# A change to a kernel

A Trainium2 kernel in Tile. Each change is traced through the code before it is run; then its result is given, and at the end why.

## The inputs

From the reference program:

~~~python
kernel_name = 'mk_adaln_ffn_d2_seqx_r4_e2e80c'
~~~

The reference program's inputs, by name, type and shape:

~~~text
x: float32 [32, 64, 1024]
cond_512: float32 [32, 128]
L0_cond_weights: float32 [4, 64, 64, 3]
L0_cond_biases: float32 [4, 64]
L0_cond_mod_w: float32 [4, 64, 128]
L0_cond_mod_b: float32 [4, 64]
L0_ffn_A: float32 [64, 16, 1024]
L0_ffn_B: float32 [64, 1024, 16]
L0_ffn_Wr: float32 [64, 1024]
L1_cond_weights: float32 [4, 64, 64, 3]
L1_cond_biases: float32 [4, 64]
L1_cond_mod_w: float32 [4, 64, 128]
L1_cond_mod_b: float32 [4, 64]
L1_ffn_qweight: int32 [128, 1024]
L1_ffn_scales: float32 [1024, 1]
L1_ffn_zeros: float32 [1024, 1]
L1_ffn_bias: float32 [1024]
~~~

## The kernel

This version passes the check below. Parts that the changes do not touch are left out, as marked.

~~~python
from contextlib import ExitStack, nullcontext
import concourse.bass as bass
import concourse.tile as tile
from concourse import mybir
from concourse.masks import make_identity
from concourse._compat import with_exitstack
F32 = mybir.dt.float32
I32 = mybir.dt.int32
F32R = mybir.dt.float32r
AF = mybir.ActivationFunctionType
ALU = mybir.AluOpType
AX = mybir.AxisListType
P = 128
C = 64
NL = 4
KT = 3
B = 32
NP = B // 2
L = 1024
HL = L // 2
HQ = HL // 2 + 1
NC = L // P
H = 512
E = 64
R = 16
TOPK = 16
PACK = 8
QW = L + 2
QC = QW // 3
SCALING = 2.0
EPS = 1e-8 * C * KT
LOW = -3.0e38
NT = 7
NB = 9
CHUNKS = ((0, 18), (18, 41), (41, 64))
AW = E + E * R
BITS = 12
RADIX = float(1 << BITS)
YD, YO, YE = HQ, 3 * HQ, 4 * HQ + 1
XD, XE, Y, FW = L + 4, 3 * HQ - 1, YE + 4 * P, 8 * P
O_XE = 2 * XD
O_Y = O_XE + 2 * XE
O_FW = O_Y + 2 * Y
CV = O_FW + 2 * FW
@with_exitstack
def adaln_ffn_kernel(ctx: ExitStack, tc: tile.TileContext, t, out: bass.AP):
    nc = tc.nc
    PS = bass.MemoryType.PSUM
    const = ctx.enter_context(tc.tile_pool(name="const", bufs=1))
    dram = ctx.enter_context(tc.tile_pool(name="dram", bufs=1, space=bass.MemoryType.DRAM))
    wk = ctx.enter_context(tc.tile_pool(name="wk", bufs=2))
    wts = ctx.enter_context(tc.tile_pool(name="wts", bufs=1))
    tok = ctx.enter_context(tc.tile_pool(name="tok", bufs=2))
    tiny = ctx.enter_context(tc.tile_pool(name="tiny", bufs=1))
    cps = ctx.enter_context(tc.tile_pool(name="cps", bufs=3, space=PS))
    mps = ctx.enter_context(tc.tile_pool(name="mps", bufs=1, space=PS))
    fps = ctx.enter_context(tc.tile_pool(name="fps", bufs=4, space=PS))
    halves = [slice(0, C), slice(C, P)]
    def cpst(name):
        return cps.tile([P, H], F32, tag="cps", name=name)
    def mpst(name):
        return mps.tile([P, H], F32, tag="mps", name=name)
    def fpst(name):
        return fps.tile([P, H], F32, tag="fps", name=name)
    ident = const.tile([P, P], F32, name="ident")
    make_identity(nc, ident)
    cv = const.tile([P, CV], F32, name="cv")
    cw = const.tile([P, NL, KT, P], F32, name="cw")
    cu = const.tile([P, KT, P], F32, name="cu")
    tw = const.tile([P, 2, 2, C], F32, name="tw")
    iw = const.tile([P, 6, 2, C], F32, name="iw")
    w3p = const.tile([P, 2, C], F32, name="w3p")
    c0 = const.tile([P, 3, P], F32, name="c0")
    sty0 = const.tile([P, B], F32, name="sty0")
    al0 = const.tile([P, B], F32, name="al0")
    be0 = const.tile([P, B], F32, name="be0")
    al1 = const.tile([P, B], F32, name="al1")
    al2 = const.tile([P, B], F32, name="al2")
    alp = const.tile([P, NL, NP], F32, name="alp")
    bep = const.tile([P, NL, NP], F32, name="bep")
    styp = const.tile([P, NP], F32, name="styp")
    rows = const.tile([B, 2, C], F32, name="rows")
    re = const.tile([P, 2, 2, P], F32, name="re")
    xg = const.tile([P, NP, 2, 8], F32, name="xg")
    eps = const.tile([P, 1], F32, name="eps")
    condT = const.tile([P, B], F32, name="condT")
    x1d = dram.tile([NP, P, 4, L // 4], F32, name="x1d")
    x1e = dram.tile([NP, P, 2, XE], F32, name="x1e")
    hgd = dram.tile([NP, P, L], F32, name="hgd")
    rowd = dram.tile([2, B, 2, C], F32, name="rowd")
    red = dram.tile([2, NP, 2, 2, 2, C], F32, name="red")
    def xdv(n):
        return cv[:, (n % 2) * XD : (n % 2 + 1) * XD]
    def xev(n):
        o = O_XE + (n % 2) * XE
        return cv[:, o : o + XE]
    def yv(n):
        o = O_Y + (n % 2) * Y
        return cv[:, o : o + Y]
    def fwv(n):
        o = O_FW + (n % 2) * FW
        return cv[:, o : o + FW]
    def tokens(tag, name, dt=F32R):
        return tok.tile([P, NC, P], dt, tag=tag, name=name, bufs=1 if tag == "td" else 2)
    def block(k, shape, dt, name):
        return wts.tile(shape, dt, tag=f"w{k}", name=name)
    def high(src, name):
        v = wk.tile([P, H], I32, tag="hi", name=name, bufs=2)[:, : src.shape[1]]
        nc.vector.tensor_scalar(
            v, src.bitcast(I32), BITS, BITS, ALU.logical_shift_right, ALU.logical_shift_left
        )
        return v.bitcast(F32)
    done, tbl, outers = {}, {}, {}
    WHOLE = (0, 1)
    def zeros_once():
        nc.vector.memset(eps, EPS)
        nc.gpsimd.memset(cw.rearrange("p b c d -> p (b c d)"), 0.0)
        nc.gpsimd.memset(cu.rearrange("p c d -> p (c d)"), 0.0)
        for v in (tw, iw):
            nc.gpsimd.memset(v.rearrange("p a b c -> p (a b c)"), 0.0)
        nc.gpsimd.memset(w3p[C:, 1], 0.0)
        nc.gpsimd.memset(re.rearrange("p a b c -> p (a b c)"), 0.0)
        nc.gpsimd.memset(c0.rearrange("p c d -> p (c d)"), 0.0)
    def factors(i, *rooms):
        used = [0 for _ in rooms]
        def tmp(*shape):
            n = 1
            for s in shape:
                n *= s
            k = next(k for k, v in enumerate(rooms) if used[k] + n <= v.shape[1])
            v = rooms[k][:, used[k] : used[k] + n]
            used[k] += n
            if len(shape) == 2:
                v = v.rearrange("p (a b) -> p a b", a=shape[0])
            if len(shape) == 3:
                v = v.rearrange("p (a b c) -> p a b c", a=shape[0], b=shape[1])
            return v
# ... lines 138 to 188 left out
                done["blur"] = nc.gpsimd.tensor_copy(
                    iw[hs, o : o + len(k), o], t0[hs, 1 + k[0] : 2 + k[-1] : 2]
                )
# ... lines 192 to 207 left out
        ps = cpst(f"w2t{i}")
# ... lines 209 to 218 left out
        def bib(l):
            return bi[:, l : l + 1].to_broadcast([P, B])
# ... lines 221 to 232 left out
        for h, hs in enumerate(halves):
# ... lines 234 to 239 left out
            )
        yield
        tm, cst = tmp(B), tmp(B)
        for l, src in ((2, be[:, 1]), (3, tm)):
            ps = mpst(f"cs{i}_{l}")[:, :B]
            for k in range(KT):
                nc.tensor.matmul(ps, cw[:, l, k], src, start=(k == 0), stop=(k == KT - 1))
            dst = tm if l == 2 else cst
            nc.vector.scalar_tensor_tensor(dst, ps, 8.0, al[:, l], ALU.mult, ALU.mult)
            nc.vector.tensor_tensor(dst, dst, be[:, l], ALU.add)
            if l == 2:
                yield
        last_rows(i, 1, cst)
        nc.sync.dma_start(rowd[i], rows)
        yield
    def last_rows(i, k, v):
        ps = mpst(f"rows{i}_{k}")
        nc.tensor.transpose(ps[:B, :C], v[:C], ident[:C, :C])
        nc.scalar.copy(rows[:, k], ps[:B, :C])
        if i == 0:
            ps = fpst(f"rows{i}_{k}b")[:, : 4 * C].rearrange("p (n c) -> p n c", n=4)
            for n in range(4):
                nc.tensor.matmul(
                    ps[:, n],
                    ident[:B, n : n + 1].to_broadcast([B, P]),
                    rows[:, k],
                    start=True,
                    stop=True,
                )
            for p in WHOLE:
                if k == 0:
                    tbl[i, p] = wk.tile([P, 2, 2, C], F32, tag="tbl", name=f"tbl{i}_{p}", bufs=3)
                nc.scalar.copy(tbl[i, p][:, :, k], ps[:, 2 * p : 2 * p + 2])
    def split_weights(raw, w, ks, into, name):
        for k in ks:
            ws = block(k, [P, 3, w], F32R, f"{name}{k}")
            for c in range(0, w, H):
                cs = slice(c, min(c + H, w))
                h = high(raw[k][:, cs], f"{name}h{k}_{c}")
                nc.gpsimd.tensor_tensor(ws[:, 1, cs], raw[k][:, cs], h, ALU.subtract)
                nc.scalar.copy(ws[:, 0, cs], h)
            nc.vector.scalar_tensor_tensor(
                ws[:, 2], ws[:, 1], -RADIX, ws[:, 0], ALU.mult, ALU.add
            )
            into.append(ws)
    def load_a():
        raw = []
        wr = t["wrT"].rearrange("(s q) e -> s q e", q=NC)
        av = t["aT"].rearrange("(s q) f -> s q f", q=NC)
        for n, (a, b) in enumerate(((0, 3), (3, 6), (6, 8))):
            r = block(5 + n, [P, 3, AW], F32, f"araw{n}")
            nc.gpsimd.dma_start(r[:, : b - a, :E], wr[:, a:b])
            nc.gpsimd.dma_start(r[:, : b - a, E:], av[:, a:b])
            raw += [r[:, j] for j in range(b - a)]
        return raw
    def load_b(ks, into):
        for k in ks:
            r = cv[:, k * L : (k + 1) * L]
            nc.sync.dma_start(r, t["bm"][k * P : (k + 1) * P])
            into.append(r)
    def load_q():
        qw = wk.tile([P, L], I32, tag="w4", name="qw", bufs=3)
        nc.sync.dma_start(qw, t["qweight"])
        return qw
    def unpacked(qw):
        wq = []
        for j in range(PACK):
            if j % 3 == 0:
                w = block(j // 3, [P, 3, QW], F32R, f"wq{j}")
            v = w[:, j % 3]
            nc.gpsimd.memset(v[:, 0:1].bitcast(F32), 1.0)
            nc.gpsimd.memset(v[:, 1:2].bitcast(F32), 0.0)
            for c in range(2):
                nib = wk.tile([P, H], I32, tag="hi", name=f"nib{j}_{c}", bufs=2)
# ... lines 314 to 327 left out
    def ends(i, lo, hi, room, behind=()):
# ... lines 329 to 332 left out
        def tmp(w):
            v = room[:, used[0] : used[0] + n * w].rearrange("p (n w) -> p n w", w=w)
            used[0] += n * w
            return v
        def scaled(dst, ps, l):
            a = alp[:, l, lo:hi].unsqueeze(2).to_broadcast([P, n, dst.shape[2]])
            b = bep[:, l, lo:hi].unsqueeze(2).to_broadcast([P, n, dst.shape[2]])
            nc.vector.tensor_tensor(dst, ps, a, ALU.mult)
            eng.tensor_tensor(dst, dst, b, ALU.add)
        def sides(v):
            return v.rearrange("p n (s w) -> p n s w", s=2)
        xe = tmp(14)
# ... lines 345 to 347 left out
        behind = iter(behind)
        def next_behind():
            v = next(behind, None)
            return tc.issue_after(v.ins) if v else nullcontext()
# ... lines 352 to 357 left out
        ps = mpst(f"ye{g}")[:, : n * 10].rearrange("p (n w) -> p n w", w=10)
# ... lines 359 to 367 left out
        ps = mpst(f"ue{g}")[:, : n * 18].rearrange("p (n w) -> p n w", w=18)
# ... lines 369 to 380 left out
        yield
        def blur(dst, v, count):
            m = sides(tmp(2 * count))
            eng.tensor_tensor(dst, v[..., 0:count], v[..., 3 : 3 + count], ALU.add)
            eng.tensor_tensor(m, v[..., 1 : 1 + count], v[..., 2 : 2 + count], ALU.add)
            nc.vector.scalar_tensor_tensor(dst, m, 3.0, dst, ALU.mult, ALU.add)
        ze = tmp(16)
        nc.gpsimd.memset(ze[:, :, 0:1], 0.0)
        nc.gpsimd.memset(ze[:, :, 15:16], 0.0)
        blur(sides(ze[:, :, 1:15]), sides(ue), 7)
        ve = tmp(16)
        nc.gpsimd.memset(ve[:, :, 0:2], 0.0)
        nc.gpsimd.memset(ve[:, :, 14:16], 0.0)
        ps = mpst(f"ve{g}")[:, : n * 12].rearrange("p (n w) -> p n w", w=12)
        for k in range(KT):
            nc.tensor.matmul(
                sides(ps), cw[:, 2, k], sides(ze)[..., k : k + 6], start=(k == 0), stop=(k == KT - 1)
            )
        with next_behind():
            scaled(ve[:, :, 2:14], ps, 2)
        bt = sides(tmp(10))
        blur(bt, sides(ve), 5)
        if i == 1:
            yield
        ps = mpst(f"re{g}")[:, : n * 4].rearrange("p (n w) -> p n w", w=4)
        for k in range(KT):
            nc.tensor.matmul(
                sides(ps), cw[:, 3, k], bt[..., k : k + 3 : 2], start=(k == 0), stop=(k == KT - 1)
            )
        rp = tmp(4)
        with next_behind():
            scaled(rp, ps, 3)
        if i == 1:
            yield
        ps = mpst(f"rt{g}")
        nc.tensor.transpose(ps[: 4 * n, :P], rp.rearrange("p n w -> p (n w)"), ident)
        rt = room[: 4 * n, used[0] : used[0] + P]
        done["re"] = nc.scalar.copy(rt, ps[: 4 * n, :P])
        if lo == 0 and i == 0:
            outers[0] = rt
        for w in range(2):
            nc.sync.dma_start(
                red[i, lo:hi, :, :, 1 - w].rearrange("n s h c -> (n s) h c"),
                rt[w : 4 * n : 2].rearrange("q (h c) -> q h c", h=2),
            )
    def tables(i, p):
        v = tbl[i, p] = wk.tile([P, 2, 2, C], F32, tag="tbl", name=f"tbl{i}_{p}", bufs=3)
        nc.sync.dma_start(
            v.rearrange("p a b c -> p (a b c)"),
            rowd[i, 2 * p : 2 * p + 2].rearrange("a b c -> (a b c)").partition_broadcast(P),
        )
    def outer_outputs(i, p):
        v = re[:, p % 2].rearrange("p h c -> p (h c)")
        for s, row in enumerate((slice(0, 1), slice(P - 1, P))):
            nc.sync.dma_start(v[row], red[i, p, s : s + 1].rearrange("s h v c -> s (h v c)"))
    def composed1(i, p):
        r = wk.tile([P, 2, 2, C], F32, tag="r3", name=f"r3_{i}_{p}", bufs=1)
        for h in range(2):
            n = 2 * p + h
            nc.vector.scalar_tensor_tensor(
                r[:, :, h],
                w3p,
                al2[:, n : n + 1],
                tbl[i, p][:, h, 0].unsqueeze(1).to_broadcast([P, 2, C]),
                ALU.mult,
                ALU.mult,
            )
        ps = (fpst if i == 1 and p > 2 else mpst)(f"g{i}_{p}")
        for k in range(2):
            nc.tensor.matmul(
                ps[:, k * P : (k + 2) * P],
                tw[:, k].rearrange("p a b -> p (a b)"),
                r.rearrange("p a b c -> p (a b c)"),
                start=(k == 0),
                stop=(k == 1),
                skip_group_check=True,
            )
        g = wk.tile([P, 3, 2, C], F32, tag="g", name=f"gs{i}_{p}", bufs=1)
        v = ps[:, : 3 * P].rearrange("p (k h c) -> p k h c", k=3, h=2)
        for h in range(2):
            n = 2 * p + h
            nc.scalar.activation(g[:, :, h], v[:, :, h], AF.Copy, scale=al1[:, n : n + 1])
        return g
    def composed2(i, p, g):
        ps = mpst(f"f{i}_{p}")
# ... lines 466 to 468 left out
        for m, (e, n, k) in enumerate(steps):
            v = gv[:, 0::2] if k == 0 else gv[:, 1:2]
            done["f"] = nc.tensor.matmul(
                pv[:, n : n + 2 - k],
                iw[:, e].rearrange("p a b -> p (a b)"),
                v,
                start=(m == 0),
                stop=(m == len(steps) - 1),
                skip_group_check=True,
            )
        pv = ps.rearrange("p (n h c) -> p n h c", n=4, h=2)
        fw = []
        for h in range(2):
            f = fwv(h)
            once = i == 0 and p == 0
            f8 = f[:, : 8 * C].rearrange("p (k c) -> p k c", c=C)
            nc.scalar.copy(f8[:, 0::2], pv[:, :, h])
            copy = nc.vector.tensor_copy if once else nc.scalar.copy
            copy(f8[:C, 1::2], pv[C:, :, h])
            copy(f8[C:, 1:7:2], pv[:C, 1:, h])
            v = f[:, : 4 * P].rearrange("p (a two b) -> p a two b", two=2, b=P)
            (nc.vector if once else nc.gpsimd).tensor_tensor(
                f[:, 4 * P : 6 * P].rearrange("p (a b) -> p a b", b=P),
                v[:, :, 0],
                v[:, :, 1],
                ALU.add,
            )
            done["sum"] = nc.gpsimd.tensor_tensor(
                f[:, 6 * P :], f[:, : 2 * P], f[:, 2 * P : 4 * P], ALU.add
            )
            fw.append(f)
        return fw
    def clear(i):
        for n in range(2):
            if i == 0:
                nc.gpsimd.memset(xdv(n)[:, 0 : L + 3 : L + 2], 0.0)
            nc.gpsimd.memset(fwv(n)[C:, NT * C : 8 * C], 0.0)
    def clear_y(ys):
        for y in ys:
            nc.gpsimd.memset(y[:, YO : YO + HQ + 1 : HQ], 0.0)
    def load_x(i, n):
        if i == 0:
            xd = xdv(n)
            src = t["x"][n // 2, halves[n % 2], :]
            nc.sync.dma_start(xd[:C, 2 : L + 2], src)
            done["x"] = nc.sync.dma_start(xd[C:, 1 : L + 1], src)
            return xd[:, 2 : L + 3 : 4], xd[:, 0 : L + 1 : 4], xd[:, 4 : L + 1 : 4]
        for f in range(2):
            nc.sync.dma_start(xev(n)[halves[f]], x1e[n // 2, halves[n % 2], f, :])
    def differences(n, mid, before, behind):
        xe = xev(n)
        s = sty0[:, n : n + 1]
        nc.scalar.activation(xe[:, :HQ], mid, AF.Copy, scale=s)
        nc.vector.scalar_tensor_tensor(
            xe[:, 2 * HQ - 1 :], before, s, xe[:, :HQ], ALU.mult, ALU.subtract
        )
        done["xe"] = nc.vector.scalar_tensor_tensor(
            xe[:, HQ : 2 * HQ - 1], behind, s, xe[:, : HQ - 1], ALU.mult, ALU.subtract
        )
    def modulated(n):
        nc.scalar.activation(
            xdv(n)[:, : 3 * P], c0.rearrange("p a b -> p (a b)"), AF.Copy, scale=sty0[:, n : n + 1]
        )
    def first(i, n, y):
        a = al0[:, n : n + 1]
        xe = xev(n)
        w = c0 if i == 0 else xdv(n)[:, : 3 * P].rearrange("p (a b) -> p a b", a=3)
        mid = cpst(f"c{i}_{n}_1")[:, :HQ]
        nc.tensor.matmul(mid, w[:, 1], xe[:, :HQ], start=True, stop=True)
        yt = wk.tile([P, HQ], F32, tag="yt", name=f"yt{i}_{n}", bufs=2)
        nc.scalar.activation(yt, mid, AF.Identity, bias=be0[:, n : n + 1], scale=a)
        yb, yo = y[:, :HQ], y[:, YO : YO + HQ + 1]
        for q, w_, d, o in ((0, HQ, yb, 2 * HQ - 1), (2, HQ - 1, yo[:, 1:HQ], HQ)):
            ps = cpst(f"c{i}_{n}_{q}")[:, :w_]
            done["c"] = nc.tensor.matmul(ps, w[:, q], xe[:, o : o + w_], start=True, stop=True)
            nc.vector.scalar_tensor_tensor(d, ps, a, yt[:, :w_], ALU.mult, ALU.add)
        nc.vector.memset(yb[:C, 0:1], 0.0)
        nc.vector.memset(yb[C:, HQ - 1 : HQ], 0.0)
        d = y[:, YD:YO].rearrange("p (a b) -> p a b", a=2)
        for k in range(2):
            nc.vector.tensor_tensor(d[:, k], yo[:, k : k + HQ], yb, ALU.subtract)
        e = y[:, YE:].rearrange("p (a two b) -> p a two b", a=2, two=2)
        for k in range(2):
            nc.gpsimd.tensor_tensor(
                e[:, :, k], d[:, :, 2 * k : 2 * k + HQ - 2 : 2], d[:, :, 1 : HQ - 1 : 2], ALU.subtract
            )
        return y
    def rest(i, n, y, f):
        p, h = n // 2, n % 2
        whole = i == 0 and p in WHOLE
        key = f"x{i}_{p}"
        if h == 0:
            th = tokens("th", f"th{key}", F32 if whole else F32R)
            toks[key] = [th] if whole else [th, tokens("tl", f"tl{key}")]
        hs = halves[h]
        th = toks[key][0][:, :, hs]
        both = wk.tile([P, 4 * HQ], F32, tag="rt", name=f"rt{i}_{n}", bufs=1)
        def w(k):
            return f[:, k * P : (k + 1) * P]
        d = y[:, YD:YO].rearrange("p (a b) -> p a b", a=2)
        ps = cpst(f"r{i}_{n}_0")
        for j in range(2):
            for k in range(2):
                nc.tensor.matmul(
                    ps[:, j * P : (j + 1) * P],
                    y[:, j + k : j + k + 2 * P - 1 : 2],
# ... lines 575 to 578 left out
        for j in range(2):
            nc.tensor.matmul(
                ps[:, (2 + j) * P : (3 + j) * P],
                d[:, j, 1 : HQ - 1 : 2],
                w(6 + j),
                start=True,
                stop=True,
            )
        m = both[:, H : H + 2 * P]
        done["m"] = nc.vector.tensor_tensor(
            m.rearrange("p (q c) -> p q c", c=C),
            ps[:, 2 * P :].rearrange("p (q c) -> p q c", c=C),
            tbl[i, p][:, h, 1].unsqueeze(1).to_broadcast([P, 4, C]),
            ALU.add,
        )
        nc.vector.tensor_tensor(
            both[:, :H].rearrange("p (i q b) -> p i q b", q=2, i=2),
            ps[:, : 2 * P].rearrange("p (i b) -> p i b", i=2).unsqueeze(2).to_broadcast([P, 2, 2, P]),
            m.rearrange("p (q b) -> p q b", q=2).unsqueeze(1).to_broadcast([P, 2, 2, P]),
            ALU.add,
        )
        ps = (fpst if i == 1 and p > 0 else cpst)(f"r{i}_{n}_1")
        for j in range(4):
            q, k = j % 2, j // 2
            done["r"] = nc.tensor.matmul(
                ps[:, j * P : (j + 1) * P],
                y[:, YE + (2 * q + k) * P : YE + (2 * q + k + 1) * P],
                w(q + 2 * k),
                start=True,
                stop=True,
            )
        def shape(v):
            return v.rearrange("p (k c) -> p k c", c=C)
        if whole:
            done["r0"] = nc.vector.tensor_tensor(th, shape(ps), shape(both[:, :H]), ALU.add)
            return
        nc.vector.tensor_tensor(ps, ps, both[:, :H], ALU.add)
        nc.vector.copy_predicated(
            ps.rearrange("p (j c) -> p j c", j=4)[:, 0::3],
            ident[:, 0 : P : P - 1].bitcast(I32).unsqueeze(2).to_broadcast([P, 2, P]),
            re[:, p % 2, h].unsqueeze(1).to_broadcast([P, 2, P]),
        )
        split(ps, shape, th, toks[key][1][:, :, hs], f"h{i}_{p}_{h}")
        if i == 0 and h == 1:
            scaled_low(toks[key][1])
    def outer(p):
        th = toks[f"x0_{p}"][0]
        for s, row in enumerate((0, P - 1)):
            for v in range(2):
                if p in outers:
                    src = outers[p][4 * p + 2 * s + 1 - v :][:1]
                    src = src.rearrange("a (h c) -> a h c", h=2)
                else:
                    src = red[0, p, s : s + 1, :, v]
                nc.sync.dma_start(
                    th[row : row + 1, (NC - 2) * s + v].rearrange("a (h c) -> a h c", h=2), src
                )
    def split(ps, shape, hi, lo, name):
        h = shape(high(ps, name))
        nc.vector.tensor_tensor(lo, shape(ps), h, ALU.subtract)
        nc.scalar.copy(hi, h)
    def scaled_low(v):
        v = v.rearrange("p a b -> p (a b)")
        nc.scalar.activation(v, v, AF.Copy, scale=RADIX)
    toks = {}
    def crossed(key):
        if key in toks and len(toks[key]) == 2:
            td = tokens("td", f"td{key}")
            done["td"] = nc.gpsimd.tensor_tensor(
                *(v.rearrange("p a b -> p (a b)") for v in (td, *toks[key])), ALU.subtract
            )
            toks[key].append(td)
    def at(k):
        return k ^ 1
    def product(chunk, key, ws, order, limbs, ks=range(NC), first=0, last=NC - 1):
        banks, cols = chunk
        n = len(toks[key])
        for l in limbs:
            if l < n:
                for k in ks:
                    w = ws[k]
                    if n > 1:
                        w = w[:, l]
                    nc.tensor.matmul(
                        banks[l == 2],
                        toks[key][l][:, order(k)],
                        w[:, cols],
                        start=(k == first and l != 1),
                        stop=(k == last and l in (2, min(n, 2) - 1)),
                    )
    Q, D = (0, 1), (2,)
    def layer0(p, ws):
        hs = wk.tile([P, AW], F32, tag="w4", name=f"hs{p}", bufs=3)
        key = f"x0_{p}"
        whole = p in WHOLE
        def joined(col, w, qd):
            dst = hs[:, col : col + w]
            if whole:
                nc.scalar.copy(dst, qd[0])
                return
            nc.scalar.activation(dst, qd[0], AF.Copy, scale=1.0 + 1.0 / RADIX)
            nc.vector.scalar_tensor_tensor(dst, qd[1], -1.0 / RADIX, dst, ALU.mult, ALU.add)
        ga = tiny.tile([P, E], F32, tag="ga", name=f"ga_{p}")
        def gates():
            s0 = hs[:, :E]
            m0 = tiny.tile([P, 8], F32, tag="m0", name=f"m0_{p}")
            m1 = tiny.tile([P, 8], F32, tag="m1", name=f"m1_{p}")
            s1 = tiny.tile([P, E], F32, tag="s1", name=f"s1_{p}")
            s2 = tiny.tile([P, E], F32, tag="s2", name=f"s2_{p}")
# ... lines 688 to 691 left out
            nm = tiny.tile([P, 1], F32, tag="nm", name=f"nm_{p}")
            nc.vector.tensor_scalar_mul(nm, m0[:, 0:1], -1.0)
            ex = tiny.tile([P, E], F32, tag="ex", name=f"ex_{p}")
            nc.scalar.activation(ex, s0, AF.Exp, bias=nm)
            su = tiny.tile([P, 1], F32, tag="su", name=f"su_{p}")
# ... lines 697 to 700 left out
        def gated(c):
            a, b = CHUNKS[c]
            v = hs[:, E + a * R : E + b * R].rearrange("p (e r) -> p e r", r=R)
            g = ga[:, a:b].unsqueeze(2).to_broadcast([P, b - a, R])
            nc.gpsimd.tensor_tensor(v, v, g, ALU.mult)
        def chunk(c):
            a, b = CHUNKS[c]
            w = (b - a) * R + (E if c == 0 else 0)
            col = a * R + (E if c > 0 else 0)
            banks = [fpst(f"h{p}_{c}_{j}")[:, :w] for j in range(1 if whole else 2)]
            return banks, slice(col, col + w)
        def done_with(c, ch):
            product(ch, key, ws, at, D)
            joined(ch[1].start, ch[1].stop - ch[1].start, ch[0])
        if whole:
            three = [chunk(c) for c in range(3)]
            ks = (2, 3, 4, 5, 0, 1, 6, 7) if p == 0 else tuple(range(NC))
            for n, k in enumerate(ks):
                for ch in three:
                    product(ch, key, ws, at, Q, (k,), ks[0], ks[-1])
                if n in (1, 2, 4, 5, 6):
                    yield
            for c, ch in enumerate(three):
                done_with(c, ch)
                if c == 0:
                    gates()
            yield
            for c in range(3):
                gated(c)
            nc.sync.dma_start(hgd[p], hs[:, E:])
            return
        two = []
        for c in range(2):
            two.append(chunk(c))
            product(two[c], key, ws, at, Q)
            yield
        for c in range(2):
            done_with(c, two[c])
# ... lines 739 to 749 left out
    def load_h(p):
        hg = wk.tile([P, L], F32, tag="w4", name=f"hg{p}", bufs=3)
        nc.sync.dma_start(hg, hgd[p])
        return hg
    def turned_h(p, hg):
        whole = p in WHOLE
        key = f"h{p}"
        th = tokens("th", f"th{key}", F32 if whole else F32R)
# ... lines 758 to 766 left out
            def d(v):
                return v[:, ks].rearrange("p a b -> p (a b)")
# ... lines 769 to 775 left out
    def load_residual(p):
        if p in WHOLE:
            v = tokens("tl", f"xres{p}", F32).rearrange("p a b -> p (a b)")
        elif p < NP - 1:
            v = cv[:, O_Y + Y : O_Y + Y + L]
        elif p < NP:
            v = wk.tile([P, L], F32, tag="w4", name="xres", bufs=3)
        else:
            return
        nc.sync.dma_start(v, t["x"][p])
        residual[p] = v
    def layer0b(p, ws):
        whole = p in WHOLE
        key = f"h{p}"
        xres = residual.pop(p)
        x1 = wk.tile([P, L], F32, tag="w4", name=f"x1_{p}", bufs=3)
        x4 = x1.rearrange("p (f j) -> p j f", f=4)
        def banks(c):
            return [fpst(f"o{p}_{c}_{j}") for j in range(1 if whole else 2)]
        def joined(c, qd):
            cs = slice(c * H, (c + 1) * H)
            v = xres[:, cs]
            if not whole:
                nc.vector.scalar_tensor_tensor(v, qd[1], -SCALING / RADIX, v, ALU.mult, ALU.add)
            nc.vector.scalar_tensor_tensor(
                x4[:, c * P : (c + 1) * P],
                qd[0].rearrange("p (j f) -> p j f", f=4),
                SCALING if whole else SCALING * (1.0 + 1.0 / RADIX),
                v.rearrange("p (j f) -> p j f", f=4),
                ALU.mult,
                ALU.add,
            )
# ... lines 808 to 829 left out
        dd = wk.tile([P, 4 * HQ], F32, tag="rt", name=f"dd{p}", bufs=1)
# ... lines 831 to 842 left out
    def load_x1(p):
        if p < NP:
            v = wk.tile([P, L], F32, tag="w4", name=f"xb_{p}", bufs=3)
            nc.sync.dma_start(v, x1d[p].rearrange("p f j -> p (f j)"))
            residual[NP + p] = v
    def with_bias(p, aux):
        if p < NP:
            o = residual[p] = wk.tile([P, L], F32, tag="w4", name=f"o1_{p}", bufs=3)
            nc.gpsimd.tensor_tensor(
                o.rearrange("p (j f) -> p j f", f=4),
                residual.pop(NP + p).rearrange("p (f j) -> p j f", f=4),
                aux[:, 2].rearrange("p (j f) -> p j f", f=4),
                ALU.add,
            )
    def layer1(p, wq, aux):
        o = residual.pop(p)
        for c in range(3):
# ... lines 860 to 862 left out
            for j, half in enumerate(toks[f"x1_{p}"]):
# ... lines 864 to 871 left out
                if j == 0:
                    yield
            if c == 2:
                with_bias(p + 1, aux)
            a = 2 if c == 0 else 0
            cs = slice(c * QC + a - 2, (c + 1) * QC - 2)
            if c == 0:
                nrs = tiny.tile([P, 1], F32, tag="nrs", name=f"nrs{p}")
                nc.vector.tensor_scalar_mul(nrs, ps[:, 0:1], -1.0)
                nc.vector.scalar_tensor_tensor(o, aux[:, 1], nrs, o, ALU.mult, ALU.add)
            s = wk.tile([P, QC], F32, tag="yt", name=f"sc{p}_{c}", bufs=2)[:, : QC - a]
            nc.vector.tensor_tensor(s, ps[:, a:], aux[:, 0, cs], ALU.mult)
            nc.gpsimd.tensor_tensor(o[:, cs], o[:, cs], s, ALU.add)
            yield
        nc.sync.dma_start(out[p], o)
    todo = [(i, p) for i in range(2) for p in range(NP)]
    LAST = NP - 4
    xin, ys, gs, fw = {}, {}, {}, {}
    def load(k, h=None):
        if k < len(todo):
            i, p = todo[k]
            for h in range(2) if h is None else (h,):
                xin.setdefault(k, []).append(load_x(i, 2 * p + h))
    def tables_of(k):
        if k < len(todo):
            tables(*todo[k])
    def outer_of(k):
        if k < len(todo):
            outer_outputs(*todo[k])
    def begin(k):
        if k < len(todo):
            i, p = todo[k]
            for h in range(2):
                if i == 0:
                    differences(2 * p + h, *xin[k][h])
                else:
                    modulated(2 * p + h)
    def compose(k):
        if k < len(todo):
            gs[k] = composed1(*todo[k])
    def conv(k, h, y=None):
        if k < len(todo):
            i, n = todo[k][0], 2 * todo[k][1] + h
            y = yv(n) if y is None else y
            ys.setdefault(k, []).append(first(i, n, y))
            if i == 1:
                load(k + 1, h)
    def weights(k):
        if k < len(todo):
            fw[k] = composed2(*todo[k], gs.pop(k))
    def later(k, h):
        if k < len(todo):
            i, p = todo[k]
            rest(i, 2 * p + h, ys[k][h], fw[k][h])
    def run(g):
        for _ in g:
            pass
    nc.sync.dma_start(condT, t["condT"])
    zeros_once()
    set0 = factors(0, *(block(k, [P, 3 * AW], F32, f"room{k}") for k in range(2)))
    next(set0)
    clear(0)
    room4 = block(4, [P, 3 * AW], F32, "room4")
    y1 = [room4[:, h * Y : (h + 1) * Y] for h in range(2)]
    clear_y([yv(0), yv(1)] + y1)
    load(0)
    with tc.issue_after(done["x"].ins):
        for s, c in enumerate((0, L - 8)):
            nc.sync.dma_start(xg[:, :, s], t["x"][:, :, c : c + 8].rearrange("n p w -> p n w"))
    for _ in range(2):
        next(set0)
    with tc.issue_after(done["blur"].ins):
        begin(0)
        compose(0)
        for h in range(2):
            conv(0, h)
    anchors = [done["xe"]]
    load(1)
    weights(0)
    with tc.issue_after(done["f"].ins):
        next(set0)
    with tc.issue_after(done["sum"].ins):
        araw = load_a()
    with tc.issue_after(done["f"].ins):
        begin(1)
        compose(1)
        for h in range(2):
            conv(1, h, y1[h])
    with tc.issue_after(done["c"].ins):
        run(set0)
    set_ends = ends(0, 0, NP, block(2, [P, 3 * AW], F32, "room2"), anchors)
    for h in range(2):
        next(set_ends)
        later(0, h)
        anchors.append(done["r0"])
    run(set_ends)
    outer(0)
    load(2)
    tables_of(2)
    behind = [done[v].ins for v in ("re", "r0")]
    with ExitStack() as stack:
        for v in behind:
            stack.enter_context(tc.issue_after(v))
        weights(1)
    wa, wb, braw = [], [], []
    for k in range(NP):
        last = k == NP - 1
        ahead = k == len(WHOLE)
        if k + 2 < NP and not ahead:
            begin(k + 2)
        if k + 2 < NP:
            outer_of(k + 2)
        if ahead:
            load(k + 3)
            tables_of(k + 3)
            for h in range(2):
                later(k + 1, h)
                conv(k + 2, h)
            weights(k + 2)
        if last:
            hg = load_h(0)
        main = layer0(k, araw if k in WHOLE else wa)
        next(main)
        if k == 0:
            with ExitStack() as stack:
                for v in behind:
                    stack.enter_context(tc.issue_after(v))
                split_weights(araw, AW, range(5), wa, "wa")
        if k + 3 < NP and not ahead:
            load(k + 3)
            tables_of(k + 3)
        beside = [[] for _ in range(5)]
        if not ahead and not last:
            beside[1] += [(later, k + 1, 0)]
            beside[3] += [(later, k + 1, 1)]
            if k + 2 < NP:
                beside[2] += [(conv, k + 2, 0), (compose, k + 2)]
                beside[4] += [(conv, k + 2, 1)]
        if k == 1:
            kept = wk.tile([P, AW], F32, tag="w4", name="kept", bufs=3)
            nc.scalar.copy(kept, araw[7])
            araw[7] = kept
            beside[1] += [(split_weights, araw, AW, (5,), wa, "wa")]
            beside[3] += [(split_weights, araw, AW, (6,), wa, "wa")]
            beside[4] += [(weights, k + 2)]
        for fs in beside:
            for f, *v in fs:
                f(*v)
            next(main)
        if last:
            load_b(range(5, NC), braw)
            turned_h(0, hg)
        elif k + 1 in WHOLE:
            outer(k + 1)
        if k + 2 < NP and not ahead and k != 1:
            weights(k + 2)
        if k == 1:
            begin(k + 3)
# ... lines 1030 to 1144 left out
def kernel(**inputs):
# ... lines 1146 to 1150 left out
    for name, a in _laid_out({k: _np.asarray(v) for k, v in inputs.items()}).items():
        arrays[f"in_{name}_dram"] = a
        args[name] = nc.dram_tensor(
            f"in_{name}_dram", a.shape, mybir.dt.from_np(a.dtype), kind="ExternalInput"
        ).ap()
    out = nc.dram_tensor("out_dram", (NP, P, L), F32, kind="ExternalOutput").ap()
# ... lines 1157 to 1161 left out
~~~

## The check

Each version is built for the chip and then run in the instruction-level simulator with its race detector on. The run must end, and the outputs must be finite and agree with the reference within bounds. A version can fail by a data race, a semaphore race, a deadlock, NaN or inf, wrong values, a read of memory that it has not written, or a refusal by the build. The simulator fills memory that was never written with NaN and refuses most reads of bytes that still belong to an earlier tile. Tile gives a tile its slot at its first write; tiles of one tag take their slots in the order in which the code first writes them, while other ready work may be reordered; a deadlock over slots is found when the kernel is built.

## Change 1, to the kernel above

~~~diff
--- before.py
+++ after.py
@@ -112,6 +112,7 @@
         return v.bitcast(F32)
     done, tbl, outers = {}, {}, {}
     WHOLE = (0, 1)
+    DIRECT = 4
     def zeros_once():
         nc.vector.memset(eps, EPS)
         nc.gpsimd.memset(cw.rearrange("p b c d -> p (b c d)"), 0.0)
@@ -257,19 +258,21 @@
         nc.tensor.transpose(ps[:B, :C], v[:C], ident[:C, :C])
         nc.scalar.copy(rows[:, k], ps[:B, :C])
         if i == 0:
-            ps = fpst(f"rows{i}_{k}b")[:, : 4 * C].rearrange("p (n c) -> p n c", n=4)
-            for n in range(4):
-                nc.tensor.matmul(
-                    ps[:, n],
-                    ident[:B, n : n + 1].to_broadcast([B, P]),
-                    rows[:, k],
-                    start=True,
-                    stop=True,
-                )
-            for p in WHOLE:
-                if k == 0:
-                    tbl[i, p] = wk.tile([P, 2, 2, C], F32, tag="tbl", name=f"tbl{i}_{p}", bufs=3)
-                nc.scalar.copy(tbl[i, p][:, :, k], ps[:, 2 * p : 2 * p + 2])
+            spread_rows(0, k)
+    def spread_rows(p, k):
+        ps = fpst(f"rows{k}_{p}")[:, :P].rearrange("p (n c) -> p n c", n=2)
+        for h in range(2):
+            n = 2 * p + h
+            nc.tensor.matmul(
+                ps[:, h],
+                ident[:B, n : n + 1].to_broadcast([B, P]),
+                rows[:, k],
+                start=True,
+                stop=True,
+            )
+        if k == 0:
+            tbl[0, p] = wk.tile([P, 2, 2, C], F32, tag="tbl", name=f"tbl0_{p}", bufs=3)
+        nc.scalar.copy(tbl[0, p][:, :, k], ps)
     def split_weights(raw, w, ks, into, name):
         for k in ks:
             ws = block(k, [P, 3, w], F32R, f"{name}{k}")
@@ -281,16 +284,20 @@
             nc.vector.scalar_tensor_tensor(
                 ws[:, 2], ws[:, 1], -RADIX, ws[:, 0], ALU.mult, ALU.add
             )
-            into.append(ws)
+            into[k] = ws
     def load_a():
-        raw = []
         wr = t["wrT"].rearrange("(s q) e -> s q e", q=NC)
         av = t["aT"].rearrange("(s q) f -> s q f", q=NC)
-        for n, (a, b) in enumerate(((0, 3), (3, 6), (6, 8))):
+        raw = [None] * NC
+        for n, parts in enumerate((((2, 5),), ((5, 6), (0, 2)), ((6, 8),))):
             r = block(5 + n, [P, 3, AW], F32, f"araw{n}")
-            nc.gpsimd.dma_start(r[:, : b - a, :E], wr[:, a:b])
-            nc.gpsimd.dma_start(r[:, : b - a, E:], av[:, a:b])
-            raw += [r[:, j] for j in range(b - a)]
+            j = 0
+            for a, b in parts:
+                nc.sync.dma_start(r[:, j : j + b - a, E:], av[:, a:b])
+                nc.sync.dma_start(r[:, j : j + b - a, :E], wr[:, a:b])
+                for q in range(a, b):
+                    raw[q] = r[:, j + q - a]
+                j += b - a
         return raw
     def load_b(ks, into):
         for k in ks:
@@ -400,8 +407,7 @@
             scaled(ve[:, :, 2:14], ps, 2)
         bt = sides(tmp(10))
         blur(bt, sides(ve), 5)
-        if i == 1:
-            yield
+        yield
         ps = mpst(f"re{g}")[:, : n * 4].rearrange("p (n w) -> p n w", w=4)
         for k in range(KT):
             nc.tensor.matmul(
@@ -410,8 +416,7 @@
         rp = tmp(4)
         with next_behind():
             scaled(rp, ps, 3)
-        if i == 1:
-            yield
+        yield
         ps = mpst(f"rt{g}")
         nc.tensor.transpose(ps[: 4 * n, :P], rp.rearrange("p n w -> p (n w)"), ident)
         rt = room[: 4 * n, used[0] : used[0] + P]
@@ -486,8 +491,11 @@
             copy = nc.vector.tensor_copy if once else nc.scalar.copy
             copy(f8[:C, 1::2], pv[C:, :, h])
             copy(f8[C:, 1:7:2], pv[:C, 1:, h])
+            fw.append(f)
+            if i == 0 and p in WHOLE:
+                continue
             v = f[:, : 4 * P].rearrange("p (a two b) -> p a two b", two=2, b=P)
-            (nc.vector if once else nc.gpsimd).tensor_tensor(
+            nc.gpsimd.tensor_tensor(
                 f[:, 4 * P : 6 * P].rearrange("p (a b) -> p a b", b=P),
                 v[:, :, 0],
                 v[:, :, 1],
@@ -496,7 +504,6 @@
             done["sum"] = nc.gpsimd.tensor_tensor(
                 f[:, 6 * P :], f[:, : 2 * P], f[:, 2 * P : 4 * P], ALU.add
             )
-            fw.append(f)
         return fw
     def clear(i):
         for n in range(2):
@@ -506,9 +513,9 @@
     def clear_y(ys):
         for y in ys:
             nc.gpsimd.memset(y[:, YO : YO + HQ + 1 : HQ], 0.0)
-    def load_x(i, n):
+    def load_x(i, n, room=None):
         if i == 0:
-            xd = xdv(n)
+            xd = xdv(n) if room is None else room
             src = t["x"][n // 2, halves[n % 2], :]
             nc.sync.dma_start(xd[:C, 2 : L + 2], src)
             done["x"] = nc.sync.dma_start(xd[C:, 1 : L + 1], src)
@@ -529,21 +536,8 @@
         nc.scalar.activation(
             xdv(n)[:, : 3 * P], c0.rearrange("p a b -> p (a b)"), AF.Copy, scale=sty0[:, n : n + 1]
         )
-    def first(i, n, y):
-        a = al0[:, n : n + 1]
-        xe = xev(n)
-        w = c0 if i == 0 else xdv(n)[:, : 3 * P].rearrange("p (a b) -> p a b", a=3)
-        mid = cpst(f"c{i}_{n}_1")[:, :HQ]
-        nc.tensor.matmul(mid, w[:, 1], xe[:, :HQ], start=True, stop=True)
-        yt = wk.tile([P, HQ], F32, tag="yt", name=f"yt{i}_{n}", bufs=2)
-        nc.scalar.activation(yt, mid, AF.Identity, bias=be0[:, n : n + 1], scale=a)
+    def differences_of(y):
         yb, yo = y[:, :HQ], y[:, YO : YO + HQ + 1]
-        for q, w_, d, o in ((0, HQ, yb, 2 * HQ - 1), (2, HQ - 1, yo[:, 1:HQ], HQ)):
-            ps = cpst(f"c{i}_{n}_{q}")[:, :w_]
-            done["c"] = nc.tensor.matmul(ps, w[:, q], xe[:, o : o + w_], start=True, stop=True)
-            nc.vector.scalar_tensor_tensor(d, ps, a, yt[:, :w_], ALU.mult, ALU.add)
-        nc.vector.memset(yb[:C, 0:1], 0.0)
-        nc.vector.memset(yb[C:, HQ - 1 : HQ], 0.0)
         d = y[:, YD:YO].rearrange("p (a b) -> p a b", a=2)
         for k in range(2):
             nc.vector.tensor_tensor(d[:, k], yo[:, k : k + HQ], yb, ALU.subtract)
@@ -552,6 +546,41 @@
             nc.gpsimd.tensor_tensor(
                 e[:, :, k], d[:, :, 2 * k : 2 * k + HQ - 2 : 2], d[:, :, 1 : HQ - 1 : 2], ALU.subtract
             )
+    def first(i, n, y, x):
+        a = al0[:, n : n + 1]
+        p = n // 2
+        if i == 0 and p in WHOLE:
+            yb, yo = (y[:, o : o + w] for o, w in zip(((0, YO), (YD, YE))[p], (HQ, HQ + 1)))
+        else:
+            yb, yo = y[:, :HQ], y[:, YO : YO + HQ + 1]
+        if i == 0 and p < DIRECT:
+            w = wk.tile([P, 2, P], F32, tag="cm", name=f"cm{n}", bufs=2)
+            nc.scalar.activation(w, c0[:, 0::2], AF.Copy, scale=sty0[:, n : n + 1])
+            mid, before, behind = x
+            for q, d, v in ((0, yb, before), (2, yo[:, 1:HQ], behind)):
+                ps = cpst(f"c{i}_{n}_{q}")[:, : d.shape[1]]
+                nc.tensor.matmul(ps, w[:, 1 - q // 2], mid[:, : d.shape[1]], start=True, stop=False)
+                done["c"] = nc.tensor.matmul(ps, w[:, q // 2], v, start=False, stop=True)
+                nc.scalar.activation(d, ps, AF.Identity, bias=be0[:, n : n + 1], scale=a)
+            nc.vector.memset(yb[:C, 0:1], 0.0)
+            nc.vector.memset(yb[C:, HQ - 1 : HQ], 0.0)
+            if p in WHOLE:
+                return yb, yo
+            differences_of(y)
+            return y
+        xe = xev(n)
+        w = c0 if i == 0 else xdv(n)[:, : 3 * P].rearrange("p (a b) -> p a b", a=3)
+        mid = cpst(f"c{i}_{n}_1")[:, :HQ]
+        nc.tensor.matmul(mid, w[:, 1], xe[:, :HQ], start=True, stop=True)
+        yt = wk.tile([P, HQ], F32, tag="yt", name=f"yt{i}_{n}", bufs=2)
+        nc.scalar.activation(yt, mid, AF.Identity, bias=be0[:, n : n + 1], scale=a)
+        for q, w_, d, o in ((0, HQ, yb, 2 * HQ - 1), (2, HQ - 1, yo[:, 1:HQ], HQ)):
+            ps = cpst(f"c{i}_{n}_{q}")[:, :w_]
+            done["c"] = nc.tensor.matmul(ps, w[:, q], xe[:, o : o + w_], start=True, stop=True)
+            nc.vector.scalar_tensor_tensor(d, ps, a, yt[:, :w_], ALU.mult, ALU.add)
+        nc.vector.memset(yb[:C, 0:1], 0.0)
+        nc.vector.memset(yb[C:, HQ - 1 : HQ], 0.0)
+        differences_of(y)
         return y
     def rest(i, n, y, f):
         p, h = n // 2, n % 2
@@ -562,9 +591,28 @@
             toks[key] = [th] if whole else [th, tokens("tl", f"tl{key}")]
         hs = halves[h]
         th = toks[key][0][:, :, hs]
-        both = wk.tile([P, 4 * HQ], F32, tag="rt", name=f"rt{i}_{n}", bufs=1)
         def w(k):
             return f[:, k * P : (k + 1) * P]
+        def shape(v):
+            return v.rearrange("p (k c) -> p k c", c=C)
+        if whole:
+            yb, yo = y
+            ps = cpst(f"r{i}_{n}")
+            for j in range(4):
+                for k in range(4):
+                    v = (yo, yb)[(j + k) % 2]
+                    o = j // 2 + k // 2 + (j % 2) * (k % 2)
+                    done["r"] = nc.tensor.matmul(
+                        ps[:, j * P : (j + 1) * P],
+                        v[:, o : o + 2 * P - 1 : 2],
+                        w(k),
+                        start=(k == 0),
+                        stop=(k == 3),
+                    )
+            c = tbl[i, p][:, h, 1].unsqueeze(1).to_broadcast([P, 2 * 4, C])
+            done["r0"] = nc.vector.tensor_tensor(th, shape(ps), c, ALU.add)
+            return
+        both = wk.tile([P, 4 * HQ], F32, tag="rt", name=f"rt{i}_{n}", bufs=1)
         d = y[:, YD:YO].rearrange("p (a b) -> p a b", a=2)
         ps = cpst(f"r{i}_{n}_0")
         for j in range(2):
@@ -607,11 +655,6 @@
                 start=True,
                 stop=True,
             )
-        def shape(v):
-            return v.rearrange("p (k c) -> p k c", c=C)
-        if whole:
-            done["r0"] = nc.vector.tensor_tensor(th, shape(ps), shape(both[:, :H]), ALU.add)
-            return
         nc.vector.tensor_tensor(ps, ps, both[:, :H], ALU.add)
         nc.vector.copy_predicated(
             ps.rearrange("p (j c) -> p j c", j=4)[:, 0::3],
@@ -714,11 +757,11 @@
             joined(ch[1].start, ch[1].stop - ch[1].start, ch[0])
         if whole:
             three = [chunk(c) for c in range(3)]
-            ks = (2, 3, 4, 5, 0, 1, 6, 7) if p == 0 else tuple(range(NC))
+            ks = (2, 3, 4, 5, 0, 1, 6, 7)
             for n, k in enumerate(ks):
                 for ch in three:
                     product(ch, key, ws, at, Q, (k,), ks[0], ks[-1])
-                if n in (1, 2, 4, 5, 6):
+                if n in (0, 1, 2, 3, 5):
                     yield
             for c, ch in enumerate(three):
                 done_with(c, ch)
@@ -887,11 +930,11 @@
     todo = [(i, p) for i in range(2) for p in range(NP)]
     LAST = NP - 4
     xin, ys, gs, fw = {}, {}, {}, {}
-    def load(k, h=None):
+    def load(k, h=None, rooms=(None, None)):
         if k < len(todo):
             i, p = todo[k]
             for h in range(2) if h is None else (h,):
-                xin.setdefault(k, []).append(load_x(i, 2 * p + h))
+                xin.setdefault(k, []).append(load_x(i, 2 * p + h, rooms[h]))
     def tables_of(k):
         if k < len(todo):
             tables(*todo[k])
@@ -899,7 +942,7 @@
         if k < len(todo):
             outer_outputs(*todo[k])
     def begin(k):
-        if k < len(todo):
+        if DIRECT <= k < len(todo):
             i, p = todo[k]
             for h in range(2):
                 if i == 0:
@@ -909,11 +952,10 @@
     def compose(k):
         if k < len(todo):
             gs[k] = composed1(*todo[k])
-    def conv(k, h, y=None):
+    def conv(k, h):
         if k < len(todo):
             i, n = todo[k][0], 2 * todo[k][1] + h
-            y = yv(n) if y is None else y
-            ys.setdefault(k, []).append(first(i, n, y))
+            ys.setdefault(k, []).append(first(i, n, yv(n), xin[k][h]))
             if i == 1:
                 load(k + 1, h)
     def weights(k):
@@ -927,59 +969,50 @@
         for _ in g:
             pass
     nc.sync.dma_start(condT, t["condT"])
+    clear(0)
     zeros_once()
     set0 = factors(0, *(block(k, [P, 3 * AW], F32, f"room{k}") for k in range(2)))
     next(set0)
-    clear(0)
     room4 = block(4, [P, 3 * AW], F32, "room4")
-    y1 = [room4[:, h * Y : (h + 1) * Y] for h in range(2)]
-    clear_y([yv(0), yv(1)] + y1)
+    x1 = [room4[:, h * XD : (h + 1) * XD] for h in range(2)]
+    for v in x1:
+        nc.gpsimd.memset(v[:, 0 : L + 3 : L + 2], 0.0)
+    clear_y([yv(0), yv(1)])
+    for h in range(2):
+        nc.gpsimd.memset(yv(h)[:, YE : YE + HQ + 1 : HQ], 0.0)
     load(0)
+    load(1, rooms=x1)
     with tc.issue_after(done["x"].ins):
-        for s, c in enumerate((0, L - 8)):
-            nc.sync.dma_start(xg[:, :, s], t["x"][:, :, c : c + 8].rearrange("n p w -> p n w"))
+        araw = load_a()
+    for s, c in enumerate((0, L - 8)):
+        nc.sync.dma_start(xg[:, :, s], t["x"][:, :, c : c + 8].rearrange("n p w -> p n w"))
     for _ in range(2):
         next(set0)
-    with tc.issue_after(done["blur"].ins):
-        begin(0)
-        compose(0)
-        for h in range(2):
-            conv(0, h)
-    anchors = [done["xe"]]
-    load(1)
+    compose(0)
+    for h in range(2):
+        conv(0, h)
     weights(0)
-    with tc.issue_after(done["f"].ins):
-        next(set0)
-    with tc.issue_after(done["sum"].ins):
-        araw = load_a()
-    with tc.issue_after(done["f"].ins):
-        begin(1)
-        compose(1)
-        for h in range(2):
-            conv(1, h, y1[h])
-    with tc.issue_after(done["c"].ins):
-        run(set0)
-    set_ends = ends(0, 0, NP, block(2, [P, 3 * AW], F32, "room2"), anchors)
+    run(set0)
+    spread_rows(1, 0)
     for h in range(2):
-        next(set_ends)
+        conv(1, h)
+    compose(1)
+    for h in range(2):
         later(0, h)
-        anchors.append(done["r0"])
-    run(set_ends)
-    outer(0)
+    spread_rows(1, 1)
+    weights(1)
     load(2)
     tables_of(2)
-    behind = [done[v].ins for v in ("re", "r0")]
-    with ExitStack() as stack:
-        for v in behind:
-            stack.enter_context(tc.issue_after(v))
-        weights(1)
-    wa, wb, braw = [], [], []
+    set_ends = ends(0, 0, NP, block(2, [P, 3 * AW], F32, "room2"))
+    next(set_ends)
+    next(set_ends)
+    wa, wb, braw = {}, {}, []
     for k in range(NP):
         last = k == NP - 1
         ahead = k == len(WHOLE)
         if k + 2 < NP and not ahead:
             begin(k + 2)
-        if k + 2 < NP:
+        if 0 < k < NP - 2:
             outer_of(k + 2)
         if ahead:
             load(k + 3)
@@ -993,20 +1026,25 @@
         main = layer0(k, araw if k in WHOLE else wa)
         next(main)
         if k == 0:
-            with ExitStack() as stack:
-                for v in behind:
-                    stack.enter_context(tc.issue_after(v))
-                split_weights(araw, AW, range(5), wa, "wa")
+            with tc.issue_after(done["r0"].ins):
+                split_weights(araw, AW, (3, 0, 1, 2, 4), wa, "wa")
         if k + 3 < NP and not ahead:
-            load(k + 3)
             tables_of(k + 3)
+            if k + 2 >= DIRECT:
+                load(k + 3)
         beside = [[] for _ in range(5)]
+        if k == 0:
+            beside[0] += [(next, set_ends)]
+            beside[2] += [(next, set_ends)]
+            beside[3] += [(run, set_ends), (outer, 0), (outer_of, 2)]
         if not ahead and not last:
             beside[1] += [(later, k + 1, 0)]
             beside[3] += [(later, k + 1, 1)]
             if k + 2 < NP:
                 beside[2] += [(conv, k + 2, 0), (compose, k + 2)]
                 beside[4] += [(conv, k + 2, 1)]
+                if k + 2 < DIRECT:
+                    beside[4] += [(load, k + 3)]
         if k == 1:
             kept = wk.tile([P, AW], F32, tag="w4", name="kept", bufs=3)
             nc.scalar.copy(kept, araw[7])
~~~

### Trace

1. Hunks in order.
- `DIRECT = 4` added.
- `last_rows` at i=0 calls `spread_rows(0, k)`, two matmuls into an `fps` bank and a copy to `tbl[0, p]`.
- `split_weights` stores `into[k]`; `load_a` moves to `nc.sync`, with a new slice-to-block map over tags w5..w7.
- `ends` yields twice more at i=0.
- `composed2` skips the sums `f[:, 4P:]` for pairs 0 and 1.
- `load_x` takes a `room`; `first` gains a direct path with tag `cm` ([P,2,P], bufs=2) and packs pairs 0/1 at (0,YO) and (YD,YE).
- `rest` for whole pairs becomes 16 matmuls into one `cps` bank.
- `layer0` order and yields change; `load`, `begin`, `conv`, the prologue and the first loop trips are rescheduled.

2. Constants: HQ=257, YD=257, YO=771, YE=1029, Y=1541, XD=1028, XE=770. CV = 2056+1540+3082+2048 = 8726.

3. Does `cm` fit?
- const: cv 34904, cw 6144, cu 1536, tw 1024, iw 3072, w3p 512, c0 1536, ident 512, five [P,32] tiles 640, alp and bep 512, styp 64, rows 512, re 2048, xg 1024, condT 128, eps padded 32: 54200 bytes.
- wts: 8 x 13056 = 104448. tok: 5 x 4096 = 20480.
- wk: hi 4096, tbl 3072, r3 1024, g 1536, yt 2 x 1376, rt 4128, w4 3 x 4352, together 29664; `cm` adds 2048, giving 31712.
- tiny, printed: 1184.
- Total 212024 against about 208 KiB (224 - 16), so about 968 bytes remain. The tiles in the left-out lines are unseen (`aux` fits a block of 13056). The printed total fits, narrowly.

4. Does the direct convolution compute the same result? Before, q=0 gave c1·mid + c0·(before-mid). Now it gives c2·mid + c0·before, equal when c1 = c0+c2. For q=2 the old form is c1·mid + c2·(behind-mid), the new `w[:, 0]` on mid plus `w[:, 1]` on behind, with the same condition. That is the standard three-product form for y0=a·x0+b·x1, y1=a·x1+b·x2. The filling of `c0` is in left-out `factors`; the form agrees with it. Scale, bias and `sty0` carry over.

5. Widths. `xd[:, 2:1027:4]` has 257 columns, `0:1025:4` has 257, `4:1025:4` has 256; destinations are yb 257 and `yo[:, 1:HQ]` 256. Only even columns are read. Columns 0 and 1026 are zeroed by `clear(0)` or the `x1` memsets; the rest lies inside both DMA ranges. Each output is below 512 fp32, one bank. The two matmuls are adjacent with start, then stop.

6. Packed y. Pair 0 uses 0..256 and 771..1028; pair 1 uses 257..513 and 1029..1286. They are disjoint. End columns 771 and 1028 come from `clear_y`, 1029 and 1286 from the new memset. Pair 2 needs 771 and 1028 still zero: pair 0 writes only `yo[:, 1:HQ]` and pair 1 never touches them.

7. Whole `rest`. Let z interleave yo[0], yb[0], yo[1], and so on. The operand for (j,k) is z[4t+j+k], and `o = j//2 + k//2 + (j%2)*(k%2)` equals (j+k)//2. At j=k=3, o=3 and the last index is 257, inside yo's 258. At j=3,k=2, yb index 2+254=256 is the last.
The old j=0: yb0(w0+w1)+yb1(w2+w3)+d0[1](w0+w2)+(d0[0]-d0[1])w0 = yo0w0+yb0w1+yo1w2+yb1w3. Old j=1 gives yb0w0+yo1w1+yb1w2+yo2w3, and old j=2 gives yo1w0+yb1w1+yo2w2+yb2w3. All match.
The bias is broadcast to [P,8,C] as `m` was. Each j group finishes before the next `start`; the Trainium skill's PSUM page says a start clears the bank's bits and not its data, so finished columns survive.

8. Do skipped sums get read? Whole pairs read only `w(0)`..`w(3)`. Pair 2 onward computes the sums.

9. Tables. `tbl[0,1]` component 0 is written by `spread_rows(1, 0)` before `compose(1)`, component 1 by `spread_rows(1, 1)` before `later(1, h)`. `rows` still holds i=0. Third slot: `tables_of(2)`. `tables_of(3)` follows `later(0,*)`, `tables_of(4)` follows `later(1,1)`. No slot cycle.

10. x buffers. Pair 1 sits in room4, 2056 of 3264 columns. `load(2)` follows `conv(0,*)`; `load(3)` is in `beside[4]` after `conv(2,1)`; `load(4)` after `conv(3,1)`. `begin(4)` at the end of k=1 finds `xin[4]`, and `load(5)` comes at k=2. k=3: `begin(5)`, then `load(6)`. For i=1, `load(k+1, h)` appends before the next conv; the first such load is in left-out lines.

11. Yields. `main` yields at n=0,1,2,3,5 and once after the chunks: six, against one `next` plus five. At k=0 `outer(0)` is in `beside[3]`, before n=4,5 (k=0,1, reading tokens 1,0) and n=6,7 (tokens 7,6). n=0..3 read tokens 3,2,5,4, which `outer` does not write.
`ends`: the passing code called `next` twice at i=0, so it had at least two yields, one of them hidden. Now at least four, matching two plus two `next` calls before `run`.

12. Does tag w2 deadlock? `split_weights` first writes wa2 in the code before `ends` finishes with room2. The release waits on all accessors. The remaining `ends` work needs `mps`, room2 and constants; `hi` tiles blocked behind wa2 are not needed by it, nor by `later(1,*)`, `conv(2,*)` or `compose(2)`. It can be scheduled first. The old code had the same shape with y1 in room4, read after wa4's write.

13. Same question for w5 at k=1. `split_weights(5)` runs after n=1, while raw[4] in w5 is read at n=2. That matmul waits on tokens and `araw` only. For w6, raw[0] and raw[1] are read at n=4,5, again independent of wa6. `later(2,*)` precedes each split in its list, so its `hi` tiles come first. No cycle.

14. `load_a`: block 5 holds 2,3,4; block 6 holds 5,0,1; block 7 holds 6,7. Every raw entry is set and `kept` still replaces 7. `wa` and `wb` as dicts serve `ws[k]`. Issuing on `nc.sync` needs no cast.

15. `outer_of(2)` runs after `run(set_ends)` wrote `red`, and before `later(2,0)`; `outer_of(3)` is at k=1. `outer(1)` follows `later(1,1)`. All DRAM readers follow their writers.

16. No fault found. The riskiest new access is room2 in late `ends` beside the pending wa2, closed because those instructions use no `hi` or w-tag tile behind it. The narrow SBUF total (about 968 bytes) is the residual build risk. The forecast is a pass.

Verdict before the run: it passes the check (chance of passing: 82 in 100).

### Result

The version passed the check. It also gave the right result on a Trainium2 chip.

## Why change 1 passed

A near version produced NaN or inf:

~~~text
NonfiniteError: red_110 has 256 nan elements, 100%
~~~

From that version to this one:

~~~diff
--- before.py
+++ after.py
@@ -970,8 +970,8 @@
             pass
     nc.sync.dma_start(condT, t["condT"])
+    clear(0)
     zeros_once()
     set0 = factors(0, *(block(k, [P, 3 * AW], F32, f"room{k}") for k in range(2)))
     next(set0)
-    clear(0)
     room4 = block(4, [P, 3 * AW], F32, "room4")
     x1 = [room4[:, h * XD : (h + 1) * XD] for h in range(2)]
@@ -983,5 +983,6 @@
     load(0)
     load(1, rooms=x1)
-    araw = load_a()
+    with tc.issue_after(done["x"].ins):
+        araw = load_a()
     for s, c in enumerate((0, L - 8)):
         nc.sync.dma_start(xg[:, :, s], t["x"][:, :, c : c + 8].rearrange("n p w -> p n w"))
@@ -1012,5 +1013,5 @@
         if k + 2 < NP and not ahead:
             begin(k + 2)
-        if k + 2 < NP:
+        if 0 < k < NP - 2:
             outer_of(k + 2)
         if ahead:
@@ -1026,13 +1027,15 @@
         next(main)
         if k == 0:
-            split_weights(araw, AW, (3, 0, 1, 2, 4), wa, "wa")
+            with tc.issue_after(done["r0"].ins):
+                split_weights(araw, AW, (3, 0, 1, 2, 4), wa, "wa")
         if k + 3 < NP and not ahead:
-            load(k + 3)
             tables_of(k + 3)
+            if k + 2 >= DIRECT:
+                load(k + 3)
         beside = [[] for _ in range(5)]
         if k == 0:
             beside[0] += [(next, set_ends)]
             beside[2] += [(next, set_ends)]
-            beside[3] += [(run, set_ends), (outer, 0)]
+            beside[3] += [(run, set_ends), (outer, 0), (outer_of, 2)]
         if not ahead and not last:
             beside[1] += [(later, k + 1, 0)]
@@ -1041,4 +1044,6 @@
                 beside[2] += [(conv, k + 2, 0), (compose, k + 2)]
                 beside[4] += [(conv, k + 2, 1)]
+                if k + 2 < DIRECT:
+                    beside[4] += [(load, k + 3)]
         if k == 1:
             kept = wk.tile([P, AW], F32, tag="w4", name="kept", bufs=3)
~~~

The easiest place to break was the DRAM scratch `red`, because this change moves its writer later. The final store of `ends`, `nc.sync.dma_start(red[i, lo:hi, ...])`, used to finish in the prologue. It is now traced only in `run, set_ends` inside `beside[3]` of trip k=0.

`outer_outputs(0, 2)` reads `red[0, 2, s : s + 1]`, which is 2·2·64 = 256 elements per row. In the near version, `if k + 2 < NP: outer_of(k + 2)` issued that read at the top of k=0, before any code had written `red`. The dependency tracker orders a read only behind writes already traced, so the fill value came back. The message fits exactly: `red_110 has 256 nan elements, 100%`.

The passing version uses `if 0 < k < NP - 2` and `(run, set_ends), (outer, 0), (outer_of, 2)`, so writer precedes reader. Row pair 2 is still ready before `later(2, 0)` at k=1. In the kernel before the change, `run(set_ends)` ahead of the loop protected the unguarded call.

The near version's `load(3)` before `conv(2, h)` would also have overwritten `xdv` under the direct path. The message does not reach it; not run separately. The deciding rule, that the simulator fills memory that was never written with NaN, comes from the stated check; the order comes from the code.

The trace in hindsight. The forecast was right. Step 15 decided it: it places `outer_of(2)` after `run(set_ends)` and before `later(2,0)`. Step 10 correctly closed the second risk, `load(3)` after `conv(2,1)`.

Step 3 has one false count: "cv 34904" leaves out the 32-byte padding that the step gives `eps` and `yt`. Padded, cv is 34912, the total is 212032 and about 800 bytes of about 212,800 remain, not "968", a figure step 16 repeats. The build's acceptance settles the space doubt, including the unseen tiles.

Step 4 rested on c1 = c0+c2, filled in left-out `factors`; the correct outputs support it. Step 11 inferred a hidden yield in `ends`; its count held. Steps 12 and 13 predicted no slot cycle, which the build confirms.

To carry over. When a generator that ends in a DRAM store is deferred into a loop, check every reader of that DRAM tensor, including prefetch calls at the loop's top, against the new place of the store in first-trip code order.
